# A change to a kernel

A Trainium2 kernel in raw Bass. Each change is traced through the code before it is run; then its result is given, and at the end why.

## The inputs

The reference program's inputs, by name, type and shape:

~~~text
x: float32 [16, 128, 128]
ctx_2048: float32 [16, 128, 256]
itok_Bx1_68_817: int32 [16, 1]
mask_BxS2_if0: int32 [16, 128]
mask_BxS2_fk1: float32 [16, 128]
g_xattn: float32 [4]
g_ffn: float32 [4]
L0_xattn_b: float32 [128]
L0_ffn_Wg: float32 [8, 128]
L0_ffn_bg: float32 [8]
L0_ffn_W1: float32 [8, 512, 128]
L0_ffn_b1: float32 [8, 512]
L0_ffn_W3: float32 [8, 512, 128]
L0_ffn_b3: float32 [8, 512]
L0_ffn_W2: float32 [8, 128, 512]
L0_ffn_b2: float32 [8, 128]
L1_xattn_W_in: float32 [128, 128]
L1_xattn_b_in: float32 [128]
L1_xattn_g_res: float32 [128]
L1_xattn_g_init: float32 [256]
L1_ffn_w1_w: float32 [512, 128]
L1_ffn_w1_s: float32 [512]
L1_ffn_w2_w: float32 [512, 128]
L1_ffn_w2_s: float32 [512]
L1_ffn_h1_w: float32 [512, 512]
L1_ffn_h1_s: float32 [512]
L1_ffn_h2_w: float32 [512, 512]
L1_ffn_h2_s: float32 [512]
L1_ffn_w3_w: float32 [128, 512]
L1_ffn_w3_s: float32 [128]
L2_xattn_W_src: float32 [256, 256]
L2_xattn_b_src: float32 [256]
L2_xattn_W_tgt: float32 [128, 128]
L2_xattn_b_tgt: float32 [128]
L2_xattn_W_out: float32 [128, 256]
L2_xattn_b_out: float32 [128]
L2_ffn_Wg: float32 [128, 8]
L2_ffn_bg: float32 [8]
L2_ffn_W1: float32 [8, 128, 512]
L2_ffn_b1: float32 [8, 512]
L2_ffn_W2: float32 [8, 512, 128]
L2_ffn_b2: float32 [8, 128]
L2_ffn_gamma: float32 [128]
L2_ffn_beta: float32 [128]
L3_xattn_w_qkv: float32 [384, 128]
L3_xattn_w_proj: float32 [128, 128]
L3_xattn_b_proj: float32 [128]
L3_ffn_router_w: float32 [128, 8]
L3_ffn_router_b: float32 [8]
L3_ffn_we_gate: float32 [8, 128, 128]
L3_ffn_we_up: float32 [8, 128, 128]
L3_ffn_we_down: float32 [8, 128, 128]
~~~

## The kernel

This version passes the check below. Parts that the changes do not touch are left out, as marked.

~~~python
from contextlib import ExitStack
import numpy as np
import concourse.bass as bass
from concourse import mybir
F32 = mybir.dt.float32
F32R = mybir.dt.float32r
I32 = mybir.dt.int32
U32 = mybir.dt.uint32
ALU = mybir.AluOpType
ACT = mybir.ActivationFunctionType
AX = mybir.AxisListType
NBAT = 16
# ... lines 13 to 25 left out
def places(cols):
    at, out = 0, {}
    for name, n in cols:
        out[name] = (at, at + n)
        at += n
    return out, at
# ... lines 32 to 39 left out
        self.sem = ctx.enter_context(nc.semaphore("s_" + name))
# ... lines 41 to 45 left out
        self.sem = ctx.enter_context(nc.semaphore("s_" + name))
        self.n = 0
    def up(self):
        self.n += 1
        return self.sem, 1
# ... lines 51 to 69 left out
class Kernel:
    def __init__(self, nc, ctx, A, out):
        self.nc, self.ctx, self.A, self.out = nc, ctx, A, out
        self.sig = Names(nc, ctx)
        self.dv, self.po, self.ac = (Chain(nc, ctx, n) for n in ("dve_chain", "pool_chain", "act_chain"))
        self.phase_end = self.sig("phase_end")
        self.phases = 0
        self.SA, self.SB = (ctx.enter_context(nc.psum_tensor(f"banks{i}", [128, 1024], F32)) for i in range(2))
        self.PS = [t[:, 512 * i:512 * i + 512] for t in (self.SA, self.SB) for i in range(2)] + \
                  [ctx.enter_context(nc.psum_tensor(f"bank{i}", [128, 512], F32)) for i in range(4, 8)]
        sb = self.sb
        self.X = sb(ctx, "X", [128, NBAT, 128])
# ... lines 82 to 99 left out
        self.GB = sb(ctx, "GB", [128, 2, 128])
        self.ident = self.cp("ident")
        self.raw_in = [self.sig("raw0_loaded"), self.sig("raw1_loaded")]
        self.raw_freed = {}
    def sb(self, stack, name, shape, dt=F32):
        return stack.enter_context(self.nc.sbuf_tensor(name, shape, dt))
# ... lines 106 to 117 left out
    def wt(self, n, a=0, b=None):
        s, e = WSP[n]
        return self.WS[:, s + a:(s + b if b is not None else e)]
# ... lines 121 to 134 left out
        for _ in range(n):
# ... lines 136 to 154 left out
        nc, A, sig = self.nc, self.A, self.sig
# ... lines 156 to 159 left out
        CTX, X, BR, VC = self.CTX, self.X, self.BR, self.VC
# ... lines 161 to 182 left out
        mul, add = (1.0 + LN_EPS, LN_EPS * LN_EPS) if rms else (over, over * LN_EPS)
# ... lines 184 to 194 left out
        pool, po, rs, mv = self.nc.gpsimd, self.po, self.RS[:, slot, :], self.ST[:, slot, 0:2]
# ... lines 196 to 202 left out
class Heads:
    beside = False
    companions = True
    def __init__(self, K, st, tag, HD, NB, NV, extra=0):
        self.K, self.HD, self.NB, self.NV = K, HD, NB, NV
        self.step = 32 // HD
        self.NH = 128 // HD
        self.NG = self.NH // 4
        self.W = 128 * self.NG
        self.P = self.NH * NB // 8
        self.WO = 32 * self.NH
        sb = K.sb
        self.QT = sb(st, f"QT{tag}", [128, 4, self.W])
        self.NM = sb(st, f"NM{tag}", [128, 4, self.NH])
        self.NMT = sb(st, f"NMT{tag}", [self.NH, 2, 128])
        self.EE = sb(st, f"EE{tag}", [128, 2, 2 * self.P, 512])
        self.VV = sb(st, f"VV{tag}", [128, NV, self.WO])
        self.OT = sb(st, f"OT{tag}", [128, 2, self.WO + extra])
        self.ON = sb(st, f"ON{tag}", [128, 2, 160])
    def rows(self, ap):
        return ap.rearrange("p (h r) -> p h r", r=32)
# ... lines 224 to 227 left out
        K = self.K
# ... lines 229 to 231 left out
        pool, K, HD, po = self.K.nc.gpsimd, self.K, self.HD, self.K.po
# ... lines 233 to 235 left out
        pool.memset(v[:, :, HD:HD + 1], 1.0).then_inc(K.sig("sums_made").sem, 1)
        pool.wait_ge(*K.sig("sums_made")(1))
    def act_values(self):
        act, K, HD, n = self.K.nc.scalar, self.K, self.HD, self.NV * self.WO // 128
# ... lines 240 to 244 left out
        act.copy(v[:, :, HD:HD + 1], ones[:, 0:4 * n].unsqueeze(2)).then_inc(K.sig("sums_made").sem, 1)
    def counts(self):
        n, f = NBAT, NBAT * self.P
        return {"qc": 1, "sums_made": 1, "s1": f, "m1": f, "nm_turned": n, "nmt": n, "s2": f, "ee": f, "pv": n, "ot": n, "o_turned": n,
                "on": n, "part": self.parted} | {f"q{i}": 16 * 4 for i in range(4)} | {f"qm{i}": 16 * 4 for i in range(4)}
    parted = 0
    def fills(self, n):
        return self.P * n
    def places(self, p, i):
        if self.NB == 2:
            return [(2 * (p // 2) + i, 2 * (p % 2) + m // 2, m % 2) for m in range(4)]
        if self.NG == 2:
            return [(2 * (m // 2) + i, m % 2, 0) for m in range(4)]
        return [(2 * p + i, m, 0) for m in range(4)]
# ... lines 259 to 273 left out
        sp, sig = self.K.nc.sync, self.K.sig
# ... lines 275 to 277 left out
    def queries_in(self, b):
        return self.K.sig(f"q{b % 4}")(16 * (b // 4 + 1))
    def largest_in(self, b):
        return self.K.sig(f"qm{b % 4}")(16 * (b // 4 + 1))
# ... lines 282 to 290 left out
    def pe_largest(self, b, T):
        pe, sig = self.K.nc.tensor, self.K.sig
        pe.wait_ge(*sig("m1")(self.fills(b + 1)))
        return pe.transpose(T[0:self.NH, :], self.NM[:, b % 4, :], self.K.ident)
    def pe_scores(self, p, b1, moving, b3, keys):
        pe, sig, K = self.K.nc.tensor, self.K.sig, self.K
        do1, do3 = 0 <= b1 < NBAT, 0 <= b3 < NBAT
        n1, n3 = self.fills(b1) + p, self.fills(b3) + p
# ... lines 299 to 310 left out
        for m in range(4):
# ... lines 312 to 315 left out
            if do1 and m % self.NB == 0:
                for i in range(2 if self.beside and not do3 else 0):
                    u, g, _ = self.places(p, i)[m]
# ... lines 319 to 322 left out
                for i in range(2):
                    u, g, _ = self.places(p, i)[m]
# ... lines 325 to 330 left out
                    ins.then_inc(sig("s1").sem, 1)
            if do3:
                if b1 >= NBAT and p == 0 and m == 0:
                    pe.wait_ge(*sig("m1")(self.fills(NBAT)))
                for i in range(2 if b1 >= NBAT and self.companions else 0):
                    u, g, kb = self.places(p, i)[m]
# ... lines 337 to 339 left out
                for i in range(2):
                    u, g, kb = self.places(p, i)[m]
# ... lines 342 to 346 left out
                    ins.then_inc(sig("s2").sem, 1)
    def pe_values(self, b, slots, h0, h1):
        pe, sig, NB = self.K.nc.tensor, self.K.sig, self.NB
# ... lines 350 to 359 left out
        pe, sig = self.K.nc.tensor, self.K.sig
        pe.wait_ge(*sig("ot")(b + 1))
        self.turn(T, self.OT[:, b % 2, 0:self.WO], self.NH // 4).then_inc(sig("o_turned").sem, 1)
    def act_largest(self, b, T):
        act, sig = self.K.nc.scalar, self.K.sig
        act.wait_ge(*sig("nm_turned")(b + 1))
        if b >= 2:
            act.wait_ge(*self.largest_in(b - 2))
        return act.copy(self.NMT[:, b % 2, :], T[0:self.NH, :])
    def act_exp(self, b, p):
        act, sig = self.K.nc.scalar, self.K.sig
        if p == 0 and b >= 2:
            act.wait_ge(*sig("pv")(b - 1))
        act.wait_ge(*sig("s2")(self.fills(b) + p + 1))
        act.activation(self.EE[:, b % 2, 2 * p:2 * p + 2, :].rearrange("p i k -> p (i k)"), self.K.SB[:, :],
                       ACT.Exp).then_inc(sig("ee").sem, 1)
    def act_gather(self, b):
        act, sig = self.K.nc.scalar, self.K.sig
        act.wait_ge(*sig("pv")(b + 1))
        if b >= 2:
            act.wait_ge(*sig("o_turned")(b - 1))
        act.copy(self.OT[:, b % 2, 0:self.WO], self.K.PS[4][:, 0:self.WO]).then_inc(sig("ot").sem, 1)
    def dve_max(self, b, p):
        dve, sig, src = self.K.nc.vector, self.K.sig, self.K.SA[:, :]
        nm = self.NM[:, b % 4, :]
        if p == 0 and b >= 4:
            dve.wait_ge(*sig("nm_turned")(b - 3))
        if self.NB == 2:
            out = nm.rearrange("p (u g) -> p u g", u=4)[:, 2 * (p // 2):2 * (p // 2) + 2, 2 * (p % 2):2 * (p % 2) + 2]
            src = src.rearrange("p (i g k) -> p i g k", i=2, g=2)
        elif self.NG == 2:
            out = nm.rearrange("p (a i g) -> p i a g", a=2, i=2)
            src = src.rearrange("p (i a g k) -> p i a g k", i=2, a=2, g=2)
        else:
            out, src = nm[:, 8 * p:8 * p + 8], src.rearrange("p (m k) -> p m k", m=8)
        dve.wait_ge(*sig("s1")(self.fills(b) + p + 1))
        dve.tensor_reduce(out, src, AX.X, ALU.max, negate=True).then_inc(sig("m1").sem, 1)
    def dve_out(self, b, T):
        dve, sig, dv, NH, HD = self.K.nc.vector, self.K.sig, self.K.dv, self.NH, self.HD
        o3 = self.rows(T[:, 0:self.WO])
        on = self.ON[:, b % 2, :]
        rc = on[:, 128:128 + NH].unsqueeze(2)
# ... lines 402 to 404 left out
        dve.tensor_tensor(on[:, 0:128].rearrange("p (h d) -> p h d", d=HD), o3[:, :, 0:HD],
                          rc.to_broadcast([128, NH, HD]), ALU.mult).then_inc(sig("on").sem, 1)
    def pe_keys_in(self, b):
        raise NotImplementedError
class Heads0(Heads):
    def pe_keys_in(self, b):
        pe, sig = self.K.nc.tensor, self.K.sig
        pe.wait_ge(*sig(f"keys_in{b // 4}")(16))
        if b == 0:
            pe.wait_ge(*sig("key_masks")(16 * 4))
        if b % 4 == 0 and b >= 4:
            pe.wait_ge(*sig("key_masks")(16 * (b + 4)))
class Heads2(Heads):
    def pe_keys_in(self, b):
        pe, sig = self.K.nc.tensor, self.K.sig
        pe.wait_ge(*sig(f"keys_in{b % 4}")(16 * (b // 4 + 1)))
        if b == 0:
# ... lines 422 to 428 stand in the diff
        if b % 4 == 0:
            pe.wait_ge(*sig(f"context_in{b // 4}")(16))
class Attn0:
    LAST = NBAT + 3
    def __init__(self, K, st, early):
        self.K, self.early = K, early
# ... lines 435 to 438 left out
        self.XN = K.sb(st, "XN0", [128, 2, 128])
# ... lines 440 to 442 left out
        early.BT = K.sb(st, "BTA0", [128, 8, 128], F32R)
# ... lines 444 to 447 left out
        self.H = Heads0(K, st, "0", 8, 1, 4)
# ... lines 449 to 451 left out
        K = self.K
# ... lines 453 to 455 left out
    def counts(self):
        n = NBAT
        return self.H.counts() | {"stats": n, "xn1": n, "x_turned": n, "qcc": n, "vv": n, "x_done": n,
                                  "key_masks": 16 * 16} | {f"kx{i}": 1 for i in range(2)} | \
            {"bm": 1, "itok": 16, "b0": 16} | {f"{n}{i}": 16 for n in ("x", "ctx") for i in range(1, 4)} | \
            {f"dep{n}": 4 for n in ("", "_eq", "_count", "_cb", "_cum", "_sc", "_mix", "_mt", "_uu", "_sum", "_ms", "_rs")} | {f"keys_in{i}": 16 for i in range(4)}
# ... lines 462 to 464 left out
    def sp_keys(self, g):
        K, sig, sp = self.K, self.K.sig, self.K.nc.sync
        if g < 2:
            sp.wait_ge(*sig(f"kx{g}")(1))
        else:
            sp.wait_ge(*sig("s2")(self.H.fills(4 * g - 4)))
        c = 4 * g % 8
        sp.dma_start(self.KT[0:128:4, c:c + 4, :], K.A["keys"][:, 4 * g:4 * g + 4, :]).then_inc(sig(f"keys_in{g}").sem, 16)
    def sp_masks(self, b0, b1):
        K, sig, sp = self.K, self.K.sig, self.K.nc.sync
# ... lines 475 to 479 left out
        K, H, sig, sp = self.K, self.H, self.K.sig, self.K.nc.sync
# ... lines 481 to 485 left out
        X, CTX = K.X, K.CTX
# ... lines 487 to 516 left out
    def pe(self):
        K, H, sig, pe = self.K, self.H, self.K.sig, self.K.nc.tensor
        A, B, C = (K.PS[i][:, :] for i in (5, 6, 7))
        read_a, read_b, read_c = [], [], [sig("bidx")(1)]
        for s in range(0, self.LAST + 1):
            b1, b2, b3, b4 = s - 1, s - 2, s - 3, s - 4
            keys = lambda kb, r, c: self.KT[r, b3 % 8, c:c + 128]
            moving = lambda r, c: self.KT[r, b1 % 8, c:c + 128]
            K.unused(4, 8 if s in (8, 12, 16) else 0)
            H.pe_scores(0, b1, moving, b3, keys)
            if s < NBAT:
# ... lines 528 to 530 left out
                pe.transpose(A[:, 0:128], self.XN[:, s % 2, :], K.ident).then_inc(sig("x_turned").sem, 1)
                read_a = [sig("qcc")(s + 1)]
            if 0 <= b2 < NBAT:
                for r in read_c:
                    pe.wait_ge(*r)
                H.pe_largest(b2, C[:, 0:128]).then_inc(sig("nm_turned").sem, 1)
                read_c = [sig("nmt")(b2 + 1)]
            g, part = self.stage(s - 1)
            if 0 <= g < NGRP and part == 0:
# ... lines 540 to 545 left out
                read_b = [sig("dep_cb")(g + 1)]
# ... lines 547 to 550 left out
                H.pe_values(b4, [b4 % 4], 0, 16).then_inc(sig("pv").sem, 1)
            K.unused_free(6, 8 if s in (6, 9, 13, 16) else 0, read_b)
            H.pe_scores(1, b1, moving, b3, keys)
            if 0 <= b4 < NBAT:
# ... lines 555 to 557 left out
                read_a = [sig("on")(b4 + 1)]
            if 0 <= g < NGRP:
                for r in read_c:
                    pe.wait_ge(*r)
                if part == 0:
# ... lines 563 to 567 left out
                    read_c = [sig("dep_sc")(g + 1)]
                elif part == 1:
                    pe.wait_ge(*sig("dep_sc")(g + 1))
                    pe.matmul(C, K.cp("dec"), self.SC[:, :], start=True, stop=True).then_inc(sig("dep_mix").sem, 1)
                    read_c = [sig("dep_mt")(g + 1)]
                else:
# ... lines 574 to 579 left out
                    read_c = [sig("dep")(g + 1)]
            read_b = self.early.pe(s, read_b)
    def act(self):
        K, H, sig, act = self.K, self.H, self.K.sig, self.K.nc.scalar
        A, C = K.PS[5][:, :], K.PS[7][:, :]
# ... lines 585 to 610 left out
        K, sig, dve, dv = self.K, self.K.sig, self.K.nc.vector, self.K.dv
# ... lines 612 to 619 left out
    def dve(self):
        K, H, sig, dve, dv = self.K, self.H, self.K.sig, self.K.nc.vector, self.K.dv
        A, B, C = (K.PS[i][:, :] for i in (5, 6, 7))
# ... lines 623 to 651 left out
                                         in1=K.X[:, b4, :], op0=ALU.mult, op1=ALU.add).then_inc(sig("x_done").sem, 1)
# ... lines 653 to 663 left out
        K, sig, dve, dv, SQ = self.K, self.K.sig, self.K.nc.vector, self.K.dv, self.K.SQ
# ... lines 665 to 672 left out
    def pool_small(self, s):
        K, sig, pool, po = self.K, self.K.sig, self.K.nc.gpsimd, self.K.po
# ... lines 675 to 691 left out
        K, sig, dve, dv = self.K, self.K.sig, self.K.nc.vector, self.K.dv
# ... lines 693 to 706 left out
        K, sig, dve, dv = self.K, self.K.sig, self.K.nc.vector, self.K.dv
# ... lines 708 to 721 left out
        K, sig, dve = self.K, self.K.sig, self.K.nc.vector
# ... lines 723 to 727 left out
        K, sig, dve = self.K, self.K.sig, self.K.nc.vector
# ... lines 729 to 738 left out
        K, sig, dve, dv = self.K, self.K.sig, self.K.nc.vector, self.K.dv
# ... lines 740 to 749 left out
    def pool_normal(self, b):
        K, sig, pool = self.K, self.K.sig, self.K.nc.gpsimd
        if b >= 2:
            pool.wait_ge(*sig("x_turned")(b - 1))
# ... lines 754 to 756 left out
    def pool(self):
        K, H, sig, pool = self.K, self.H, self.K.sig, self.K.nc.gpsimd
# ... lines 759 to 763 left out
        for s in range(0, self.LAST + 1):
# ... lines 765 to 767 left out
            if 0 <= bv < NBAT:
                if bv % 4 == 0:
                    pool.wait_ge(*sig(f"ctx{bv // 4}")(16))
                if bv >= 4:
                    pool.wait_ge(*sig("pv")(bv - 3))
# ... lines 773 to 780 left out
            self.early.pool(s)
class Features:
    def __init__(self, K, XB, banks):
        self.K, self.XB, self.banks = K, XB, banks
    def dve_normal(self, g, n, slot):
        K = self.K
# ... lines 787 to 790 left out
        K, pe = self.K, self.K.nc.tensor
        pe.wait_ge(*K.sig("xn")(n))
        K.turn4(pe, T, self.XB[g]).then_inc(K.sig("xn_turned").sem, 1)
    def act_hi(self, n, g, T):
        K, act = self.K, self.K.nc.scalar
        act.wait_ge(*K.sig("xn_turned")(n))
        act.copy(K.XTh[:, 512 * g:512 * g + 512], T).then_inc(K.sig("xt_hi").sem, 1)
    def dve_lo(self, n, g, T):
        K, dve, c = self.K, self.K.nc.vector, slice(512 * g, 512 * g + 512)
        dve.wait_ge(*K.sig("xt_hi")(n))
        dve.tensor_tensor(K.XTl[:, c], T, K.XTh[:, c].bitcast(F32), ALU.subtract).then_inc(K.sig("xt_lo").sem, 1)
class Early:
    def __init__(self, K, st, tag, raw0, src, WN, parts, behind, bank):
        self.K, self.raw0, self.src, self.WN, self.parts = K, raw0, src, WN, parts
        self.WH = K.sb(st, f"WHE{tag}", [128, WN], F32R)
        self.WL = K.sb(st, f"WLE{tag}", [128, WN], F32R)
# ... lines 807 to 813 stand in the diff
        for e in range(2):
            self.K.sp_raw(self.raw0 + e, self.src[:, e, 0:self.WN], self.WN)
    def dve_stats(self, g):
        K, dve, dv, st = self.K, self.K.nc.vector, self.K.dv, self.K.ST[:, 5 + g, :]
# ... lines 818 to 823 left out
    def pool_rsqrt(self, g):
        K, pool, po = self.K, self.K.nc.gpsimd, self.K.po
        rs, mv = K.RS[:, 5 + g, :], K.ST[:, 5 + g, 0:8].rearrange("p (b c) -> p b c", c=2)
        pool.wait_ge(*K.sig("f_stats")(g + 1))
        pool.tensor_scalar(rs[:, 4:8], mv[:, :, 0], -1.0, 1.0, ALU.mult, ALU.mult).then_inc(*po.up())
        pool.tensor_scalar(rs[:, 0:4], mv[:, :, 1], 1.0, LN_EPS, ALU.mult, ALU.add).then_inc(*po.up())
        pool.wait_ge(*po.now())
        pool.tensor_tensor(rs[:, 0:4], rs[:, 0:4], K.HALF[:, 0:4], ALU.pow).then_inc(*po.up())
        pool.wait_ge(*po.now())
        pool.tensor_tensor(rs[:, 4:8], rs[:, 4:8], rs[:, 0:4], ALU.mult).then_inc(K.sig("f_rsqrt").sem, 1)
    def act_normal(self, g):
        K, act = self.K, self.K.nc.scalar
# ... lines 836 to 841 left out
        K, pe = self.K, self.K.nc.tensor
        pe.wait_ge(*K.sig("xn")(g + 1))
        K.turn4(pe, T, self.XNB[:, g, :]).then_inc(K.sig("xn_turned").sem, 1)
    def act_hi(self, g, T):
        K, act = self.K, self.K.nc.scalar
        act.wait_ge(*K.sig("xn_turned")(g + 1))
        act.copy(K.XTh[:, 512 * g:512 * g + 512], T).then_inc(K.sig("xt_hi").sem, 1)
    def dve_lo(self, g, T):
        K, dve, c = self.K, self.K.nc.vector, slice(512 * g, 512 * g + 512)
        dve.wait_ge(*K.sig("xt_hi")(g + 1))
        dve.tensor_tensor(K.XTl[:, c], T, K.XTh[:, c].bitcast(F32), ALU.subtract).then_inc(K.sig("xt_lo").sem, 1)
    def pe(self, s, freed):
        g = self.turn_at.get(s)
        if g is not None:
            for r in freed if g == 0 else [self.K.sig("xt_lo")(g)]:
                self.K.nc.tensor.wait_ge(*r)
            self.pe_turn(g, self.T)
# ... lines 859 to 864 left out
        K, dve = self.K, self.K.nc.vector
# ... lines 866 to 878 left out
        K, pool = self.K, self.K.nc.gpsimd
# ... lines 880 to 886 left out
class Router:
    TILES = 9, 30
    def __init__(self, K, st, tag, raw0, wname, bname, gate, tgcol, behind, bank, chunks):
        self.K, self.tag, self.raw0, self.gate, self.tgcol, self.behind = K, tag, raw0, gate, tgcol, behind
        self.wname, self.bname, self.chunks = wname, bname, chunks
        self.T = K.PS[bank][:, :]
# ... lines 893 to 920 left out
    def counts(self):
        return {"r_consts": 1, "f_stats": 4, "f_rsqrt": 4, "xn": 4, "xn_turned": 4, "r_xt": 4, "logits": 4,
                "logits_read": 4, "w_diff": 2, "w_pow": 2, "sums": 2, "ranked": 2, "rank_read": 2, "pos": 2,
                "iw": 4, "xn_out0": 32, "xn_out1": 32, "rows": 4, "columns": 4, "listed": 4, "list": 4,
                "t_sel": 2, "t_made": 2, "table": 2, "w_hi": self.chunks, "w_lo": self.chunks}
    def chunk(self, c):
        raise NotImplementedError
    def act_hi(self, c):
        K, act = self.K, self.K.nc.scalar
        hi, _, src = self.chunk(c)
# ... lines 931 to 934 left out
        K = self.K
# ... lines 936 to 939 left out
        K, sp, sig = self.K, self.K.nc.sync, self.K.sig
# ... lines 941 to 947 left out
        K, sp, sig = self.K, self.K.nc.sync, self.K.sig
# ... lines 949 to 954 left out
    def half(self, s, k):
        return self.phase(s, k) == 1
    def pe(self, s, freed):
        g = self.turns(s)
        if g is not None:
            freed = self.pe_turn(g, freed)
        g = self.phase(s, 3)
        if g is not None and g < 2:
            freed = self.pe_logits(g, freed)
        if self.half(s, 5):
            freed = self.pe_rank(0, freed)
        for j in range(2):
            if self.half(s, 6 + j):
                freed = self.pe_list(0, j, freed)
        if self.half(s, 8):
            freed = self.pe_table(0, freed)
        return freed
    def pe_turn(self, g, freed):
        K, pe, sig = self.K, self.K.nc.tensor, self.K.sig
# ... lines 974 to 979 left out
        K, pe, sig = self.K, self.K.nc.tensor, self.K.sig
# ... lines 981 to 991 left out
        K, pe, sig = self.K, self.K.nc.tensor, self.K.sig
# ... lines 993 to 1008 left out
        K, pe, sig, n = self.K, self.K.nc.tensor, self.K.sig, 2 * h + j + 1
# ... lines 1010 to 1023 left out
        K, pe, sig, T, n = self.K, self.K.nc.tensor, self.K.sig, self.T, self.TILES[h]
# ... lines 1025 to 1044 left out
        K, act, sig = self.K, self.K.nc.scalar, self.K.sig
# ... lines 1046 to 1054 left out
        K, act, sig = self.K, self.K.nc.scalar, self.K.sig
# ... lines 1056 to 1065 left out
        K, sig, dve = self.K, self.K.sig, self.K.nc.vector
# ... lines 1067 to 1070 left out
        sig, dve, op = self.K.sig, self.K.nc.vector, self.dve_small
# ... lines 1072 to 1087 left out
        sig, dve, op, rm, b = self.K.sig, self.K.nc.vector, self.dve_small, self.RM, slice(8 * h, 8 * h + 8)
# ... lines 1089 to 1097 left out
        K, sig, dve, op = self.K, self.K.sig, self.K.nc.vector, self.dve_small
# ... lines 1099 to 1110 left out
        K, sig, dve, op = self.K, self.K.sig, self.K.nc.vector, self.dve_small
# ... lines 1112 to 1133 left out
        K, sig, dve, n = self.K, self.K.sig, self.K.nc.vector, 2 * h + j
# ... lines 1135 to 1145 left out
        K, sig, dve, op, n = self.K, self.K.sig, self.K.nc.vector, self.dve_small, 2 * h + j + 1
# ... lines 1147 to 1152 left out
        ins = dve.tensor_tensor(li, self.T[:, 0:128], li, ALU.add)
# ... lines 1154 to 1169 left out
        K, sig, dve, T, n, a = self.K, self.K.sig, self.K.nc.vector, self.T, self.TILES[h], 16 * h
# ... lines 1171 to 1297 left out
    def counts(self):
        n, w = 32 * self.chunks, self.parts + 7 * self.n_split
        return {"f_stats": 4, "f_rsqrt": 4, "xn": 4, "xn_turned": 4, "xt_hi": 4, "xt_lo": 4, "logits": 4, "logits_read": 1,
                "w_diff": 1, "w_pow": 1, "cw": 1, "c_turned": 1, "ctt": 1, "cw_out": 16, "w_hi": w, "w_lo": w,
                "h1": n, "sg": n, "second": n, "lt": 4, "l_turned": 1, "f_turned": 4,
                "f_read": 4} | {f"cbs{s}": 16 * ((31 - s) // self.NC + 1) for s in range(self.NC)}
# ... lines 1304 to 1464 left out
    def counts(self):
        n = self.NT
        return self.R.counts() | self.sums.counts() | {
            "b_raw": 16, "bi_hi": 1, "bi": 1, "xt_done": n, "xh": n, "xl": n, "one": n, "h1": n, "sg": n, "t_turned": n,
            "second": n, "y": n, "y_pos": 2} | \
            {f"xg{i}": 16 * len(range(i, n, 4)) for i in range(4)} | {f"ys{i}": 16 * len(range(i, n, 3)) for i in range(3)}
# ... lines 1471 to 1595 left out
    def pe(self):
        K, pe, sig, R = self.K, self.K.nc.tensor, self.K.sig, self.R
        es = {}
        read = R.pe_turn(3, R.pe_logits(2, []))
        read = R.pe_logits(3, read)
        self.pe_turn(0)
        for i in range(self.NT + 2):
            if 1 <= i < self.NT - 1:
                self.pe_turn(i + 1)
            if i < self.NT:
                if i == 0:
                    pe.wait_ge(*sig("bi")(1))
                    pe.wait_ge(*sig("w_lo")(self.R.chunks))
                pe.wait_ge(*sig("xl")(i + 1))
                pe.wait_ge(*sig("one")(i + 1))
                es[i] = self.expert(i)
                self.pe_first(i, es[i])
            if i == 0:
                self.pe_turn(1)
            if 0 <= i - 1 < self.NT:
                self.pe_units(i - 1)
            if 0 <= i - 2:
                self.pe_second(i - 2, es[i - 2])
            read = self.pe_router(i, read)
            self.pe_lead(i)
# ... lines 1621 to 1764 left out
    def counts(self):
        n = self.NT
        return super().counts() | Lead.counts() | {"h2": n, "tt": n, "st": n, "w2_hi": 8, "w2_lo": 6, "w2_lo_p": 2} | {"w2_in": 16}
# ... lines 1768 to 1857 left out
    def counts(self):
        n = self.NT
        return super().counts() | Lead3.counts() | {"sh": n, "sl": n}
# ... lines 1861 to 1927 left out
    def counts(self):
        n = len(self.seq)
        return super().counts() | {"h2": n, "prod": n, "tc": n, "fin": 4, "wd": 16}
# ... lines 1931 to 1956 left out
    def pe(self):
        K, sig, pe = self.K, self.K.sig, self.K.nc.tensor
        N = len(self.seq)
        for i in range(N + 3):
            if i < N:
                e, g, k = self.seq[i]
                c = slice(512 * g, 512 * g + 512)
                if e == 0:
                    pe.wait_ge(*sig("xt_lo")(g + 1))
                if g == 0:
                    pe.wait_ge(*sig("w_lo")(self.w_count(e)))
                if i >= 2:
                    pe.wait_ge(*sig("sg")(i - 1))
                K.three(pe, self.bank1(i), *self.w(e, 0, 128), K.XTh[:, c], K.XTl[:, c]).then_inc(sig("h1").sem, 1)
                if i >= 2:
                    pe.wait_ge(*sig("prod")(i - 1))
                K.three(pe, self.bank2(i), *self.w(e, 128, 256), K.XTh[:, c], K.XTl[:, c]).then_inc(sig("h2").sem, 1)
            if i == 1:
                self.early_part.pe_turn(3, self.turned(3))
            if i == self.LOGITS:
                for h in range(NGRP):
                    self.pe_logits(h, self.turned(h))
            if i == self.LTURN:
                self.pe_logits_turn(K.PS[5][:, :])
            if i == self.WEIGHTS:
                self.pe_weights(K.PS[6][:, :])
            for j in range(self.summed(i - 1), self.summed(i)):
                self.pe_second(j)
        for g in range(NGRP):
            pe.wait_ge(*sig("fin")(g + 1))
            if g == 0:
                pe.wait_ge(*sig("sg")(N))
                pe.wait_ge(*sig("prod")(N))
            K.turn4(pe, K.PS[g][:, :], self.acc(g)).then_inc(sig("f_turned").sem, 1)
# ... lines 1991 to 2066 left out
    def counts(self):
        return {"summed": self.n} | {f"ga{i}": 32 * len(range(i, self.n, 4)) for i in range(4)}
# ... lines 2069 to 2095 left out
    def counts():
        return {"l_stats": 2, "l_rsqrt": 2, "l_xn": 2, "l_turned": 2, "l_hi": 2, "l_lo": 2, "l_win": 1, "l_read": 1}
# ... lines 2098 to 2177 left out
    def counts(self):
        return self.sums.counts() | {
            "stats": 6, "rsqrt": 6, "xn": 6, "xn_turned": 6, "xt_hi": 6, "xt_lo": 6, "win": 3, "w1_hi": 16, "w1_lo": 16,
            "m_h": 64, "m_act": 52, "m_prod": 16, "m_hi": 48, "m_lo": 48, "m_y": 4, "m_turned": 4, "m_x": 4}
# ... lines 2182 to 2219 left out
    def pe(self):
        for g in range(NGRP):
            self.pe_mlp(g)
        self.pe_last_turn(NGRP - 1)
# ... lines 2224 to 2415 left out
class Attn2(Projected):
# ... lines 2417 to 2439 left out
    def counts(self):
        n = NBAT
        return self.H.counts() | {"stats": n, "vv": n, "xn1": n, "x_biased": n, "x_turned": n, "ft": n, "kq": n, "kqc": n,
                                  "quarter": 1, "kx": 1, "neg": 1, "key_masks": 64,
                                  "proj": n, "tv": n, "outp": n, "x_done": n, "pv": n + 1,
                                  "ot": n + 1, "fk": 32} | {f"keys_in{i}": 16 * 4 for i in range(4)}
# ... lines 2446 to 2466 left out
    def pe(self):
        K, H, sig, pe = self.K, self.H, self.K.sig, self.K.nc.tensor
        A, B, C, O = (K.PS[i][:, :] for i in (5, 6, 7, 4))
# ... lines 2470 to 2473 left out
        for s in range(0, self.LAST + 1):
            b1, b3, b4, b5 = (s - i for i in (1, 3, 4, 5))
            keys = lambda kb, r, c: self.KT[r, b3 % NBAT, c:c + 128]
            moving = lambda r, c: self.KT[r, b1 % NBAT, c:c + 128]
            fc, f = self.FC[:, s % 2, :], self.FT[:, s % 7, :]
            if s < NBAT:
# ... lines 2480 to 2485 left out
                read_b = [sig("kqc")(s + 1)]
# ... lines 2487 to 2499 left out
            if s + 1 < NBAT:
# ... lines 2501 to 2503 left out
                read_a = [sig("ft")(s + 2)]
            for r in read_c:
                pe.wait_ge(*r)
            read_c = []
# ... lines 2508 to 2523 left out
            if 0 <= b1 < NBAT:
# ... lines 2525 to 2527 left out
                read_a = [sig("nmt")(b1 + 1)]
            read_b = self.early.pe(s, read_b)
# ... lines 2530 to 2537 left out
    def act(self):
        K, H, sig, act = self.K, self.H, self.K.sig, self.K.nc.scalar
        A, O = K.PS[5][:, :], K.PS[4][:, :]
        self.act_features(0)
        for s in range(0, self.LAST + 1):
            b1, b3, b4, b5 = (s - i for i in (1, 3, 4, 5))
# ... lines 2544 to 2567 left out
    def dve_rows(self, b, T):
# ... lines 2569 to 2572 left out
        if b >= 2:
            dve.wait_ge(*sig(f"keys_in{(b - 2) % 4}")(16 * ((b - 2) // 4 + 1)))
            dve.wait_ge(*self.H.queries_in(b - 2))
# ... lines 2576 to 2579 left out
    def dve(self):
        K, H, sig, dve, dv = self.K, self.H, self.K.sig, self.K.nc.vector, self.K.dv
        B, C = K.PS[6][:, :], K.PS[7][:, :]
# ... lines 2583 to 2587 left out
        for s in range(0, self.LAST + 1):
            b1, b4, b5 = s - 1, s - 4, s - 5
# ... lines 2590 to 2597 left out
            elif 0 <= b5:
                dve.wait_ge(*sig("outp")(b5 + 1))
            if s < NBAT:
                dve.wait_ge(*sig("proj")(s + 1))
                if s >= 2:
                    dve.wait_ge(*sig("vv")(s - 1))
                dve.tensor_tensor(self.TV[:, s % 2, :], C[:, 0:128], K.br("bsrc")[:, 128:256], ALU.add).then_inc(sig("tv").sem, 1)
            if 0 <= b4 < NBAT:
                H.dve_out(b4, C[:, 256:512])
            if 0 <= b5:
                self.dve_result(b5, C[:, 128:256], 2)
            self.early.dve(s)
    def pool(self):
# ... lines 2611 to 2615 left out
        for s in range(0, self.LAST + 1):
            if s + 2 < NBAT:
                self.pool_xn(s + 2)
            if s < NBAT:
                pool.wait_ge(*sig("tv")(s + 1))
                if s >= 4:
                    pool.wait_ge(*sig("pv")(s - 3))
                H.pool_values(s % 4, self.TV[:, s % 2, :], K.MK[:, s:s + 1]).then_inc(sig("vv").sem, 1)
            self.early.pool(s)
class Mixed(Projected):
    BIAS = "bproj"
    first_sum = 6
# ... lines 2628 to 2633 stand in the diff
    def dve_sum(self, b):
        K, sig, dve, dv, slot = self.K, self.K.sig, self.K.nc.vector, self.K.dv, self.slot(b)
        if b >= self.first_sum:
            self.sums.dve(b)
# ... lines 2638 to 2645 left out
    def pool_root(self, b):
        K, sig, pool, po, slot = self.K, self.K.sig, self.K.nc.gpsimd, self.K.po, self.slot(b)
        rs = K.RS[:, slot, 0:1]
        pool.wait_ge(*sig("e_stats")(b + 1 - self.MIXED))
        pool.tensor_scalar(rs, K.ST[:, slot, 1:2], 1.0, LN_EPS, ALU.mult, ALU.add).then_inc(*po.up())
        pool.wait_ge(*po.now())
        pool.tensor_tensor(rs, rs, K.HALF[:, 0:1], ALU.pow).then_inc(sig("e_rsqrt").sem, 1)
    def dve_mixed(self, b):
# ... lines 2654 to 2656 left out
        dve.scalar_tensor_tensor(out=r, in0=r, scalar=K.ST[:, slot, 0:1], in1=K.GB[:, 0, :], op0=ALU.subtract,
# ... lines 2658 to 2663 left out
class Lead3(Mixed):
# ... lines 2665 to 2667 left out
    def counts():
        return {"e_stats": 3, "e_rsqrt": 3, "stats": 3, "xn1": 2, "x_biased": 2}
class Attn3(Mixed):
# ... lines 2671 to 2685 left out
    def sp_keys(self, g):
        K, sig, sp = self.K, self.K.sig, self.K.nc.sync
        sp.wait_ge(*sig(f"kx{g}")(1))
        sp.dma_start(self.KT[0:128:4, 4 * g:4 * g + 4, :], K.A["keys"][:, 4 * g:4 * g + 4, :]).then_inc(sig(f"context_in{g}").sem, 16)
    def counts(self):
        n = NBAT
        return self.H.counts() | self.sums.counts() | {"e_stats": n - 3, "e_rsqrt": n - 3, "scaled_q": 1, "stats": n - 3, "vv": n, "vself": n, "xn1": n - 2, "x_biased": n - 2, "x_turned": n,
                                  "u_turned": n, "ft": n, "ut": n, "kq": n, "kqc": n, "proj": n, "outp": n,
                                  "x_done": n} | {f"keys_in{i}": 16 * 4 for i in range(4)} | {f"kx{i}": 1 for i in range(5)} | {f"context_in{i}": 16 for i in range(4)}
    def sp(self):
        K, H, sig, sp = self.K, self.H, self.K.sig, self.K.nc.sync
        self.sp_keys(0)
        for s in range(0, self.LAST + 1):
            b2 = s - 2
            if s == 4:
                self.early.sp()
            if 1 <= s < 4:
                self.sp_keys(s)
            if s < NBAT:
# ... lines 2705 to 2707 left out
                if s >= 4:
                    sp.wait_ge(*sig("s2")(H.fills(s - 3)))
                elif s == 0:
                    sp.wait_ge(*sig("qc")(1))
                H.sp_rows(self.KT[0:128:4, NBAT + s % 4, :], self.KQ[:, s % 2, 128:256], sig(f"keys_in{s % 4}").sem)
                H.sp_queries(s, self.KQ[:, s % 2, 0:128])
            if 0 <= b2 < NBAT:
# ... lines 2715 to 2722 stand in the diff
            b1, b2, b3, b4, b5 = (s - i for i in range(1, 6))
            own1, own3 = NBAT + b1 % 4, NBAT + b3 % 4
            moving = lambda r, c: self.KT[r, b1 % NBAT:own1 + 1:own1 - b1 % NBAT, c:c + 128]
            keys = lambda kb, r, c: self.KT[r, own3 if kb else b3 % NBAT, c:c + 128]
            slots = [b4 % 4, 4 + b4 % 4]
            def scores(j):
                H.pe_scores(j, b1, moving, b3, keys)
            def values(h):
                if 0 <= b4 < NBAT:
                    if h == 0:
                        pe.wait_ge(*sig("vv")(b4 + 1))
                        pe.wait_ge(*sig("vself")(b4 + 1))
                        if b4 >= 1:
                            pe.wait_ge(*sig("ot")(b4))
# ... lines 2737 to 2749 stand in the diff
            if 0 < s < 4:
                unused(4)
            for r in read_c:
                pe.wait_ge(*r)
            read_c = []
            if 0 <= b2 < NBAT:
                H.pe_largest(b2, C[:, 0:128]).then_inc(sig("nm_turned").sem, 1)
                read_c.append(sig("nmt")(b2 + 1))
            if 0 <= b5:
                pe.wait_ge(*sig("on")(b5 + 1))
                pe.transpose(C[:, 128:256], H.ON[:, b5 % 2, 0:128], K.ident).then_inc(sig("u_turned").sem, 1)
                read_c.append(sig("ut")(b5 + 1))
# ... lines 2762 to 2766 left out
            if s < NBAT:
                f = self.FT[:, s % 2, :]
                pe.wait_ge(*sig("ft")(s + 1))
                for r in read_b:
                    pe.wait_ge(*r)
                for g in range(2):
                    ins = pe.matmul(B[:, 128 * g:128 * g + 128], K.wt("Wqkv", 128 * g, 128 * g + 128), f, start=True, stop=True)
                ins.then_inc(sig("kq").sem, 1)
                read_b = [sig("kqc")(s + 1)]
            values(8)
            scores(2)
# ... lines 2778 to 2793 stand in the diff
                    pe.wait_ge(*r)
                H.pe_out(b4, B)
# ... lines 2796 to 2802 stand in the diff
            def exps(*js):
                if 0 <= b3 < NBAT:
                    for j in js:
                        H.act_exp(b3, j)
            if s < NBAT:
# ... lines 2808 to 2814 stand in the diff
            if 0 <= b2 < NBAT:
                H.act_largest(b2, C[:, 0:128]).then_inc(sig("nmt").sem, 1)
            if 0 <= b5:
                if b5 >= 2:
                    act.wait_ge(*sig("outp")(b5 - 1))
                act.copy(self.UT[:, b5 % 2, :], C[:, 128:256]).then_inc(sig("ut").sem, 1)
            exps(1)
            if s < NBAT:
                act.wait_ge(*sig("kq")(s + 1))
                if s >= 2:
                    act.wait_ge(*sig(f"keys_in{(s - 2) % 4}")(16 * ((s - 2) // 4 + 1)))
                    act.wait_ge(*H.queries_in(s - 2))
                act.copy(self.KQ[:, s % 2, :], B[:, 0:256]).then_inc(sig("kqc").sem, 1)
# ... lines 2828 to 2838 stand in the diff
        for s in range(0, self.LAST + 1):
            b1, b4, b5 = s - 1, s - 4, s - 5
            def largest(j):
                if 0 <= b1 < NBAT:
                    H.dve_max(b1, j)
            largest(0)
            if 3 <= s + 2 < NBAT:
                self.dve_mixed(s + 2)
            largest(1)
# ... lines 2848 to 2865 stand in the diff
                    dve.wait_ge(*sig("u_turned")(b4 - 1))
                H.dve_out(b4, B)
            if s < 3:
                self.keys_constant(dve, 1 + s)
            self.early.dve(s)
    def pool(self):
        K, H, sig, pool = self.K, self.H, self.K.sig, self.K.nc.gpsimd
        pool.tensor_scalar(K.wt("Wqkv", 0, 128), K.wt("Wqkv", 0, 128), 8.0 ** -0.5, 1.0, ALU.mult, ALU.mult).then_inc(
            sig("scaled_q").sem, 1)
        pool.wait_ge(*sig("sums_made")(1))
        for s in range(0, self.LAST + 1):
# ... lines 2877 to 2882 stand in the diff
            if s < NBAT:
                if s >= 4:
                    pool.wait_ge(*sig("pv")(s - 3))
                H.pool_values(s % 4, K.CTX[:, s, 128:256], 1.0).then_inc(sig("vv").sem, 1)
            self.early.pool(s)
def programs(P):
    P.sp()
    P.pool()
    P.act()
    P.pe()
    P.dve()
def first_two(K):
    with ExitStack() as both:
        router = Router0(K, both, "0", 0, "Wg0", "bg0", True, 4, 4, 6, 16)
        with ExitStack() as st:
            P = Attn0(K, st, router)
            programs(P)
            K.end_phase(P.counts())
        with ExitStack() as st:
            P = Routed0(K, st, router)
            programs(P)
            K.end_phase(P.counts())
def third_two(K):
    with ExitStack() as both:
        router = Router2(K, both, "2", 19, "Wg2", "bg2", False, None, 5, 6, 16)
        with ExitStack() as st:
            P = Attn2(K, st, router)
            programs(P)
            K.end_phase(P.counts())
        with ExitStack() as st:
            P = Routed2(K, st, router)
            programs(P)
            K.end_phase(P.counts())
def last_two(K):
    with ExitStack() as both:
        K.features(both, "3")
        early = Early(K, both, "3", 27, K.A["w3"], 256, 2, 5, 5)
        with ExitStack() as st:
            P = Attn3(K, st, early)
            programs(P)
            K.end_phase(P.counts())
        with ExitStack() as st:
            P = Experts3(K, st, early)
            programs(P)
            P.sp_out()
def flamingo_kernel(nc, A, out):
    with ExitStack() as ctx:
        K = Kernel(nc, ctx, A, out)
        K.setup()
        with ExitStack() as lead:
            K.lead = Lead(K, lead)
            first_two(K)
            with ExitStack() as st:
                P = Mlp(K, st, 11)
# ... lines 2937 to 3026 left out
~~~

## The check

Each version is built for the chip and then run in the instruction-level simulator with its race detector on. The run must end, and the outputs must be finite and agree with the reference within bounds. A version can fail by a data race, a semaphore race, a deadlock, NaN or inf, wrong values, a read of memory that it has not written, or a refusal by the build. The simulator fills memory that was never written with NaN and refuses most reads of bytes that still belong to an earlier tile.

## Change 1, to the kernel above

~~~diff
--- before.py
+++ after.py
@@ -422,7 +422,67 @@
             pe.wait_ge(*sig("key_masks")(16 * 4))
 class Heads3(Heads):
     beside = True
-    companions = False
+    def counts(self):
+        halves = 2 * NBAT * self.P
+        return super().counts() | {"s1": halves, "m1": halves}
+    def half(self, b, p):
+        return 2 * (self.fills(b) + p)
+    def ring(self, n):
+        return self.K.PS[(0, 1, 5)[n % 3]]
+    def pe_largest(self, b, T):
+        pe, sig = self.K.nc.tensor, self.K.sig
+        pe.wait_ge(*sig("m1")(self.half(b + 1, 0)))
+        return pe.transpose(T[0:self.NH, :], self.NM[:, b % 4, :], self.K.ident)
+    def pe_scores(self, p, b1, moving, b3, keys):
+        pe, sig, K = self.K.nc.tensor, self.K.sig, self.K
+        do1, do3 = 0 <= b1 < NBAT, 0 <= b3 < NBAT
+        n1, n3 = self.half(b1, p), self.fills(b3) + p
+        two = lambda ap: ap.rearrange("p (a k) -> p a k", a=2)
+        if do1:
+            if p == 0:
+                pe.wait_ge(*self.queries_in(b1))
+                self.pe_keys_in(b1)
+            if n1 >= 2:
+                pe.wait_ge(*sig("m1")(n1 - 1))
+        for m in range(4):
+            if do1 and m % 2 == 0:
+                for i in range(0 if do3 else 2):
+                    u, g, _ = self.places(p, i)[m]
+                    u = (u + 2) % 4
+                    r = slice(32 * u, 32 * u + 31)
+                    pe.matmul(two(K.SB[:, 512 * i + 128 * m:512 * i + 128 * m + 256]), self.QT[r, b1 % 4, 128 * g:128 * g + 128],
+                              moving(r, 128 * g), start=True, stop=True)
+                for i in range(2):
+                    u, g, _ = self.places(p, i)[m]
+                    r = slice(32 * u, 32 * u + 31)
+                    ins = pe.matmul(two(self.ring(n1 + i)[:, 128 * m:128 * m + 256]), self.QT[r, b1 % 4, 128 * g:128 * g + 128],
+                                    moving(r, 128 * g), start=True, stop=True)
+                    if m == 2:
+                        ins.then_inc(sig("s1").sem, 1)
+            if do3:
+                if m == 0:
+                    if p == 0:
+                        pe.wait_ge(*self.largest_in(b3))
+                    if n3 >= 1:
+                        pe.wait_ge(*sig("ee")(n3))
+                for i in range(2):
+                    u, g, kb = self.places(p, i)[m]
+                    u = (u + 2) % 4
+                    r = slice(32 * u, 32 * u + 32)
+                    ins = pe.matmul(K.SB[:, 512 * i + 128 * m:512 * i + 128 * m + 128], keys(kb, r, 128 * g),
+                                    self.QT[r, b3 % 4, 128 * g:128 * g + 128], start=True, stop=True)
+                if m == 3:
+                    ins.then_inc(sig("s2").sem, 1)
+    def dve_max(self, b, p):
+        dve, sig = self.K.nc.vector, self.K.sig
+        nm = self.NM[:, b % 4, :].rearrange("p (u g) -> p u g", u=4)
+        if p == 0 and b >= 4:
+            dve.wait_ge(*sig("nm_turned")(b - 3))
+        for i in range(2):
+            n = self.half(b, p) + i
+            dve.wait_ge(*sig("s1")(n + 1))
+            dve.tensor_reduce(nm[:, 2 * (p // 2) + i, 2 * (p % 2):2 * (p % 2) + 2],
+                              self.ring(n).rearrange("p (g k) -> p g k", g=2), AX.X, ALU.max, negate=True).then_inc(sig("m1").sem, 1)
     def pe_keys_in(self, b):
         pe, sig = self.K.nc.tensor, self.K.sig
         pe.wait_ge(*sig(f"keys_in{b % 4}")(16 * (b // 4 + 1)))
@@ -807,7 +867,7 @@
         self.XNB = K.sb(st, f"XNB{tag}", [128, 4, 512])
         self.T = K.PS[bank][:, :]
         self.stats_at = {4 * g + 3 + behind: g for g in range(3)}
-        self.turn_at = {16: 0, 17: 1, 14 + behind: 2}
+        self.turn_at = {17: 0, 18: 1, 14 + behind: 2}
     def part(self, k):
         return slice(k * self.WN // self.parts, (k + 1) * self.WN // self.parts)
     def sp(self):
@@ -2628,6 +2688,9 @@
     @staticmethod
     def slot(b):
         return 5 if b == 2 else (4, 8)[b % 2]
+    def pool_shift(self, b):
+        K, pool = self.K, self.K.nc.gpsimd
+        pool.tensor_tensor(K.X[:, b, :], K.X[:, b, :], K.GB[:, 1, :], ALU.add).then_inc(*K.po.up())
     def dve_shift(self, b):
         K, dve = self.K, self.K.nc.vector
         dve.tensor_tensor(K.X[:, b, :], K.X[:, b, :], K.GB[:, 1, :], ALU.add).then_inc(*K.dv.up())
@@ -2715,8 +2778,8 @@
                 H.sp_largest(b2)
     def pe(self):
         K, H, sig, pe = self.K, self.H, self.K.sig, self.K.nc.tensor
-        A, B, C = (K.PS[i][:, :] for i in (5, 6, 7))
-        read_a, read_b, read_c = [], [sig("scaled_q")(1)], []
+        B, C = (K.PS[i][:, :] for i in (6, 7))
+        read_b, read_c = [sig("scaled_q")(1)], []
         unused = lambda n: K.unused(4, n)
         unused(16)
         for s in range(0, self.LAST + 1):
@@ -2737,13 +2800,14 @@
                     ins = H.pe_values(b4, slots, h, h + 4)
                     if h == 12:
                         ins.then_inc(sig("pv").sem, 1)
+            for r in read_c:
+                pe.wait_ge(*r)
+            read_c = []
             if s < NBAT:
-                for r in read_a:
-                    pe.wait_ge(*r)
                 if s >= self.MADE:
                     pe.wait_ge(*sig("xn1")(s + 1 - self.MADE))
-                pe.transpose(A[:, 0:128], self.XN[:, s % 2, :], K.ident).then_inc(sig("x_turned").sem, 1)
-                read_a = [sig("ft")(s + 1)]
+                pe.transpose(C[:, 0:128], self.XN[:, s % 2, :], K.ident).then_inc(sig("x_turned").sem, 1)
+                read_c = [sig("ft")(s + 1)]
             if s < 3:
                 unused(8)
             scores(0)
@@ -2778,16 +2842,16 @@
             if 0 < s < 4:
                 unused(4)
             values(12)
+            for r in read_c:
+                pe.wait_ge(*r)
+            read_c = []
             if s < NBAT:
-                pe.matmul(A[:, 128:256], f, K.wt("Wqkv", 256, 384), start=True, stop=True).then_inc(sig("proj").sem, 1)
-                read_a = [sig("vself")(s + 1)]
+                pe.matmul(C[:, 384:512], f, K.wt("Wqkv", 256, 384), start=True, stop=True).then_inc(sig("proj").sem, 1)
+                read_c.append(sig("vself")(s + 1))
             if 0 <= b5:
-                for r in read_c:
-                    pe.wait_ge(*r)
-                read_c = []
                 pe.matmul(C[:, 256:384], self.UT[:, b5 % 2, :], K.wt("Wproj"), start=True, stop=True).then_inc(sig("outp").sem, 1)
                 read_c.append(sig("x_done")(b5 + 1))
-            self.early.pe(s, read_a)
+            self.early.pe(s, [sig("m1")(H.half(NBAT, 0))])
             scores(3)
             if 0 <= b4 < NBAT:
                 for r in read_b:
@@ -2796,7 +2860,7 @@
                 read_b = [sig("on")(b4 + 1)]
     def act(self):
         K, H, sig, act = self.K, self.H, self.K.sig, self.K.nc.scalar
-        A, B, C = (K.PS[i][:, :] for i in (5, 6, 7))
+        B, C = (K.PS[i][:, :] for i in (6, 7))
         H.act_values()
         for s in range(0, self.LAST + 1):
             b2, b3, b4, b5 = (s - i for i in range(2, 6))
@@ -2808,7 +2872,7 @@
                 act.wait_ge(*sig("x_turned")(s + 1))
                 if s >= 2:
                     act.wait_ge(*sig("proj")(s - 1))
-                act.copy(self.FT[:, s % 2, :], A[:, 0:128]).then_inc(sig("ft").sem, 1)
+                act.copy(self.FT[:, s % 2, :], C[:, 0:128]).then_inc(sig("ft").sem, 1)
             exps(0)
             if 0 <= b5:
                 act.wait_ge(*sig("u_turned")(b5 + 1))
@@ -2828,11 +2892,21 @@
             exps(2)
             if 0 <= b4 < NBAT:
                 H.act_gather(b4)
+            if s < NBAT:
+                act.wait_ge(*sig("proj")(s + 1))
+                if 0 <= b5:
+                    act.wait_ge(*sig("x_done")(b5 + 1))
+                if s == 0:
+                    act.wait_ge(*sig("sums_made")(1))
+                if s >= 4:
+                    act.wait_ge(*sig("pv")(s - 3))
+                act.copy(H.rows(H.VV[:, 4 + s % 4, :])[:, :, 0:8],
+                         C[:, 384:512].rearrange("p (h d) -> p h d", d=8)).then_inc(sig("vself").sem, 1)
             exps(3)
             self.early.act(s)
     def dve(self):
         K, H, sig, dve, dv = self.K, self.H, self.K.sig, self.K.nc.vector, self.K.dv
-        A, B, C = (K.PS[i][:, :] for i in (5, 6, 7))
+        B, C = (K.PS[i][:, :] for i in (6, 7))
         self.keys_constant(dve, 4)
         self.keys_constant(dve, 0)
         H.constant_rows(dve, H.QT[:, :, :].rearrange("p i w -> p (i w)"), 16, 0.0).then_inc(sig("qc").sem, 1)
@@ -2848,18 +2922,8 @@
             if s + 3 < NBAT:
                 self.dve_sum(s + 3)
             largest(2)
-            if s < NBAT:
-                dve.wait_ge(*sig("proj")(s + 1))
-                if s == 0:
-                    dve.wait_ge(*sig("sums_made")(1))
-                if s >= 4:
-                    dve.wait_ge(*sig("pv")(s - 3))
-                dve.tensor_copy(H.rows(H.VV[:, 4 + s % 4, :])[:, :, 0:8],
-                                A[:, 128:256].rearrange("p (h d) -> p h d", d=8)).then_inc(sig("vself").sem, 1)
             if 0 <= b5:
                 self.dve_result(b5, C[:, 256:384], 3)
-            if s + 3 < NBAT:
-                self.dve_shift(s + 3)
             largest(3)
             if 0 <= b4 < NBAT:
                 if b4 >= 2:
@@ -2877,6 +2941,7 @@
             if 6 <= s + 4 < NBAT:
                 self.sums.pool(s + 4)
             if s + 3 < NBAT:
+                self.pool_shift(s + 3)
                 self.pool_root(s + 3)
             if s + 2 < NBAT:
                 self.pool_xn(s + 2)
~~~

### Trace

1. The diff, hunk by hunk.
 - `Heads3` gains its own `counts`, `half`, `ring`, `pe_largest`, `pe_scores` and `dve_max`. The score banks become PS[0], PS[1], PS[5] in rotation. `s1` and `m1` count half fills. `companions = False` goes.
 - `Early.turn_at` moves g=0 and g=1 from steps 16 and 17 to 17 and 18 (bank 5).
 - `Mixed.pool_shift` is new. It writes `K.X[:, b, :]` on Pool and increments the Pool chain.
 - `Attn3.pe`: the x transpose goes to C[:, 0:128], the projection to C[:, 384:512], and the `read_c` waits move. `early.pe` gets `m1(half(NBAT, 0))`.
 - `Attn3.act`: `ft` is read from C, and the `vself` copy is added.
 - `Attn3.dve`: the `vself` copy and `dve_shift` go. `Attn3.pool`: `pool_shift(s + 3)` comes before `pool_root`.

2. Counts. With HD=8, NH=16, so P = 16*2//8 = 4 (NB=2 is the two-key layout). `half(b, p)` = 2(4b+p), running 0, 2, ..., 126. `counts` gives 2*16*4 = 128. PE increments `s1` at m == 2 for i=0 and i=1, two per call over 64 calls, giving 128. DVE increments `m1` twice per call, giving 128. `pe_largest` waits `m1(half(b+1,0))` = 8, 16, ..., 128, which is every half of b. These agree.

3. Does the ring overwrite an unread bank? Call n1 writes n1 and n1+1. Their previous tenants are n1-3 and n1-2, so n1-1 reductions are needed, and the wait is `m1(n1 - 1)`. n1=0: banks 0, 1, no wait. n1=2: banks 5, 0; m1≥1 means half 0 was read from bank 0. n1=4: banks 1, 5; m1≥3. n1=126: banks 0, 1; m1≥125 covers 123 and 124. DVE may still be reading n1-1, whose bank is the third one. The PSUM bank rule holds as well as the byte rule.

4. Is a half complete when its `s1` arrives? Matmuls for one bank are m=0 (columns 0:256) and m=2 (256:512), and the increment is on the second. The Trainium skill's TensorE page says matmuls start and complete in program order, so n1's count comes before n1+1's. Each matmul starts and stops its own group, so clearing the bank's written bits loses no sum.

5. Can two row tiles share a bank? The PSUM page warns that TensorE writes from different row tiles must not hit one bank together. `places(p, i)` for NB=2 gives u = 2*(p//2)+i, constant over m. Each ring bank therefore gets one row tile per call, and a new tenant waits through `m1`. SB bank i gets (u+2)%4, again constant over m. With `do3` true, a later fill waits `ee(n3)`. The do1 companions run only at s=1,2, into SB, before any exponent reads it. The spare writes at p=1 to p=2 do change row tile there, and between them `scores(2)` waits m1 of a half issued after the last but one spare write. The exact interval is not fixed by a wait, though the ring matmuls after the spare ones in p=1 stand before it: `m1(n1-1)` = m1(3) needs s1(3), issued after p=1's last spare writes. Matmuls complete in program order, so the spare writes are done.

6. Shape and head mapping. Output `nm[:, u, g:g+2]` is [128,2] and input is [128, 2, 256], with g = 2*(p%2)+m//2. Column block 128m, m=0 or 2, holds both key halves of one g. This matches the printed base layout. The do3 mapping uses (u+2)%4; the base's lines 342 to 346 and `pe_values` are left out, so agreement there cannot be read. Nothing printed contradicts it.

7. PS[5] is the tensor object itself, not a slice. `self.ring(n).rearrange(...)` for n%3 == 2 calls `rearrange` on it; the other uses slice first. Is that legal? The programming model shows `tensor.rearrange(...)` directly beside `tensor[:, 0:128]`, so the call is supported. A small doubt stays.

8. Bank 5 and the early turns. At s=17, g=0 waits `m1(128)`. The last score fill is `scores(3)` at s=16, already issued, and DVE reduces it at its own s=16. g=1 at s=18 waits `xt_lo(1)`, which ACT and DVE can reach at the end of their step 17. g=2 stays at 19. Keys 17, 18, 19 are distinct. The consumers' schedule lines are left out; following `turn_at` would suffice.

9. Bank 7 at bank level, step s≥5.
 - x transpose: waits the old `read_c` = `vself(s)`, `x_done(s-5)`, then sets `ft(s+1)`.
 - `pe_largest`: waits `ft(s+1)`. The ON transpose follows without waiting `nmt`. Can ACT read the bank during that write? ACT has `act.wait_ge(*sig("u_turned")(b5 + 1))` before `act_largest`, so no.
 - Projection: the loop now waits `nmt` and `ut` before the write. `outp` follows into 256:384 with no wait on `vself`. Can ACT's `vself` copy overlap it or DVE's read? ACT waits `proj(s+1)` and also `x_done(b5 + 1)`, which comes after outp and its reader. For s<5 there is no outp.
 - s≥16: only outp, and `x_done` remains in `read_c`.

10. `vself` moved to ACT. Its waits travelled: `proj`, `sums_made(1)` at s=0, and `pv(s - 3)` for slot 4+s%4, last read by batch s-4. ACT makes the ones column itself in `act_values`, so `sums_made` is reachable. PSUM reads by ACT are legal, and the SBUF output is too. FT[s%2] is still guarded by `proj(s - 1)`.

11. Did DVE lose protection with its `proj` wait? For s≥16 the old code called `dve_result` with no `proj` wait, yet needed outp of b5=11..15, so its wait has to be inside. At s<16 the same call is used.

12. Cycles. ACT at step s, after `exps(2)` and the gather, waits `x_done(b5+1)`. DVE reaches that after `largest(2)`, fed by PE `scores(2)`. That needs ee from `exps(1)` and an earlier m1. PE issues proj and outp before `scores(3)`. `scores(3)` waits ee from `exps(2)`, before the ACT wait, and m1 of p=2's first half, before `dve_result`. PE's next x transpose waits `vself(s)`, needing no later PE work. No cycle.

13. `pool_shift(b)` has no wait in front. Who else touches X[:, b]? Pool's following `pool_root(b)` increments the chain, and `pool.wait_ge(*po.now())` counts the shift too, before the op that raises `e_rsqrt`. So anything after `e_rsqrt` sees the shifted X. Could `dve_sum(b)` touch X[b] at the same time? `dve_mixed` subtracts the mean from `r` in place after the old shift, so `r` cannot be X without spoiling the normalisation. The sum and statistics are therefore on another buffer. The left-out lines 2638-2645 and 2654-2663 are the residual risk.

14. GB[:, 1, :] on Pool: who wrote it? Lead3 (batches 0 to 2) lies in the preceding phase and uses the same parameters, so they stand before the phase end. Three SBUF float32 operands of [128,128] are legal on GpSimd. Pool reads of X in `pool_xn` concern s+2, after the mix. Removing `dv.up()` only lowers a dynamic count.

15. Weighing. Every printed access closes. The riskiest new one is ACT's `vself` read of bank 7, closed by `act.wait_ge(*sig("x_done")(b5 + 1))` with PE's `vself` in `read_c`. Next is the unguarded `pool_shift`, closed downstream by `po.now()` and upstream only by inference. The forecast is a pass, with the left-out sum code the main doubt.

Verdict before the run: it passes the check (chance of passing: 75 in 100).

### Result

The version passed the check. It also gave the right result on a Trainium2 chip.

## Why change 1 passed

A near version failed with a data race:

~~~text
PsumBankConflict: PSUM bank conflict (core 0): Activation READ(bank7) and the earlier DVE READ(bank7) both use PSUM bank 7, partitions 0-31, and nothing orders them: the earlier instruction is DVE instruction #1364 and engine Activation is only synchronized with DVE instructions through #1356.
[cut]
~~~

From that version to this one:

~~~diff
--- before.py
+++ after.py
@@ -2896,5 +2896,5 @@
                 act.wait_ge(*sig("proj")(s + 1))
                 if 0 <= b5:
-                    act.wait_ge(*sig("outp")(b5 + 1))
+                    act.wait_ge(*sig("x_done")(b5 + 1))
                 if s == 0:
                     act.wait_ge(*sig("sums_made")(1))
~~~

The riskiest new overlap is in bank 7. ACT now copies `C[:, 384:512]` for `vself`, while DVE's `self.dve_result(b5, C[:, 256:384], 3)` uses other columns of the same bank. PE issues the projection and then `outp` with no `vself` wait between them, so both results can be ready together.

What keeps the engines apart is ACT's `act.wait_ge(*sig("x_done")(b5 + 1))`: ACT starts only when DVE's result for `b5` is done. Afterwards PE's next x transpose drains `read_c`, which holds `vself` and, once `b5` is valid, `x_done`.

The near version waited `outp(b5 + 1)` instead. That proves PE's write finished but says nothing about DVE's read. Its message names an Activation read and DVE instruction #1364, both reads of bank 7, with Activation synchronized only through #1356. The DVE read is likely the one in `dve_result`; the message gives no source line.

The deciding rule is the Trainium skill's PSUM page: two engines may not access one bank and quadrant together, reads against reads and disjoint columns included. The message agrees. On a chip the page reports error 1004 and mostly wrong data for colliding readers; for the near version that is not run.

The trace in hindsight. The forecast was right. Step 9 decided it by finding the `x_done` wait.

Step 12, "next x transpose waits `vself(s)`": after ACT's step s that transpose belongs to s+1 and waits `vself(s+1)`; the no-cycle result stands.

Step 9, "step s≥5" with "`x_done(s-5)`": at s=5 `read_c` holds only `vself(5)`; `x_done` enters from s=6. Its last bullet, "s≥16: only outp", holds only for the projection block: `pe_largest` still writes bank 7 at s=16 and 17, and the ON transpose goes on, both behind the `read_c` waits.

Step 5, "the last but one spare write": `s1(3)` follows all four spare writes of p=1. It also omitted the row-tile change from p=3 to the next batch's p=0, closed by `m1(7)` at n1=8.

Steps 6, 8, 11, 13 and 14 leaned on left-out lines or inference. The pass settles, for the check, the doubts on `rearrange`, the bank 5 turns and `pool_shift`.

To carry over. When a PSUM read moves to another engine, list every other engine's access to that bank and quadrant, whatever the columns, and require that one of the two is ordered after the other's completion, for example by its own wait or through another engine's wait; a wait merely on the matmul that fed the other reader does not give that.
